# A change to a kernel

A Trainium2 kernel in raw Bass. Each change is traced through the code before it is run; then its result is given, and at the end why.

## The inputs

From the reference program:

~~~python
kernel_name = 'mk_conv_preact_d1_conv_nhwc256_78d74f'
_drawn_inputs = setup_inputs
def setup_inputs(seed: int = 0):
    np.random.seed(seed)
    _w = jnp.asarray
    def _rec_inputs():
        import jax
        import jax.numpy as jnp
        _gk = jax.random.key(seed)
        x = -0.0003929 + 0.9999 * jax.random.normal(jax.random.fold_in(_gk, 1), (1, 256, 256, 256), jnp.float32)
        return x
    x = _rec_inputs()
    def _L0_conv_setup():
        import jax, jax.numpy as jnp
        import numpy as np
        EPS = 1e-05
        def _to_heads(x, B, s, i, h, d):
            return jnp.transpose(x.reshape(B, s, i, h, d), (0, 2, 3, 1, 4))
        key = jax.random.key(seed)
        ks = jax.random.split(key, 8)
        B, s, i, c = (1, 256, 256, 256)
        h, d = (8, 32)
        m = jax.random.normal(ks[0], (B, s, i, c), dtype=jnp.float32)
        msa_mask = jnp.ones((B, s, i), dtype=jnp.float32)
        sc = 1.0 / np.sqrt(c)
        return {'m': m, 'msa_mask': msa_mask, 'ln_w': jnp.ones((c,), jnp.float32), 'ln_b': jnp.zeros((c,), jnp.float32), 'wq': jax.random.normal(ks[1], (h * d, c), jnp.float32) * sc, 'wk': jax.random.normal(ks[2], (h * d, c), jnp.float32) * sc, 'wv': jax.random.normal(ks[3], (h * d, c), jnp.float32) * sc, 'wg': jax.random.normal(ks[4], (h * d, c), jnp.float32) * sc, 'bg': jnp.zeros((h * d,), jnp.float32), 'wo': jax.random.normal(ks[5], (c, h * d), jnp.float32) * sc, 'bo': jnp.zeros((c,), jnp.float32)}
    _L0_conv_all = _L0_conv_setup()
    _L0_conv_in = {k: v for k, v in _L0_conv_all.items() if k in ('msa_mask', 'ln_w', 'ln_b', 'wq', 'wk', 'wv', 'wg', 'bg', 'wo', 'bo', )}
    del _L0_conv_all
    return {
        "x": x,
        "L0_conv_msa_mask": _L0_conv_in["msa_mask"],
        "L0_conv_ln_w": _L0_conv_in["ln_w"],
        "L0_conv_ln_b": _L0_conv_in["ln_b"],
        "L0_conv_wq": _L0_conv_in["wq"],
        "L0_conv_wk": _L0_conv_in["wk"],
        "L0_conv_wv": _L0_conv_in["wv"],
        "L0_conv_wg": _L0_conv_in["wg"],
        "L0_conv_bg": _L0_conv_in["bg"],
        "L0_conv_wo": _L0_conv_in["wo"],
        "L0_conv_bo": _L0_conv_in["bo"],
    }
def setup_inputs(seed=0):
    import zlib
    import numpy as np
    out = dict(_drawn_inputs(seed))
    spreads = {'L0_conv_ln_w': (1.0, 0.2),
     'L0_conv_ln_b': (0.0, 0.1),
     'L0_conv_bg': (0.0, 2.0),
     'L0_conv_bo': (0.0, 0.1)}
    factors = {}
    for name, (base, spread) in spreads.items():
        noise = np.random.default_rng([zlib.crc32(name.encode()), seed]).standard_normal(out[name].shape)
        drawn = base * np.exp(spread * noise) if base else spread * noise
        out[name] = jnp.asarray(drawn.astype(out[name].dtype))
    for name, factor in factors.items():
        out[name] = (out[name] * factor).astype(out[name].dtype)
    return out
~~~

## The kernel

This version passes the check below. Parts that the changes do not touch are left out, as marked.

~~~python
import concourse.bass as bass
from concourse import mybir
import numpy as np
from contextlib import ExitStack
F32 = mybir.dt.float32
F32R = mybir.dt.float32r
ALU = mybir.AluOpType
ACT = mybir.ActivationFunctionType
X = mybir.AxisListType.X
P = 128
HEAD_DIM = 32
GROUPS = 32
GN_EPS = 1e-5
LN_EPS = 1e-5
MASKED = -1e9
STAT_TOKENS = 32
MASK_ROW = 96
SHIFT_ROW = 97
ROWS_MAX = 97
ROWS_ALL = 99
BANK = {("zt", 0): 0, ("zt", 1): 1, ("q", 0): 1, ("q", 1): 0, ("k", 0): 1, ("k", 1): 0, ("v", 0): 1, ("v", 1): 0,
        ("g", 0): 1, ("g", 1): 0, ("out", 0): 1, ("out", 1): 0}
KINDS = ("zt", "q", "k", "v", "g", "out", "m")
PASSES = ((0, 0), (0, 1), (1, 0))
def build_msa(nc, x, mask, ln_w, ln_b, wq, wk, wv, wg, bg, wo, bo, out):
    _, S, I, C = x.shape
    HD = wq.shape[0]
    NQ = S // P
    NC = C // P
    NM = HD // P
    NH = HD // HEAD_DIM
    PAIRS = I // 2
    STAT_TILES = S * I // (P * STAT_TOKENS)
    GC = C // GROUPS
    MT = I // P
    assert (NQ, NC, NM, NH, MT) == (2, 2, 2, 8, 2) and PAIRS % 2 == 0 and PAIRS >= 6
    SCALE = float(HEAD_DIM) ** -0.5
    LAST = 2 * PAIRS - 1
# ... lines 39 to 41 left out
    mask_rows = nc.dram_tensor("mask_rows", [I, S], F32).ap()
    ones_rows = nc.dram_tensor("ones_rows", [P, 32], F32).ap()
    rsum_rows = [nc.dram_tensor(f"rsum_rows{b}", [P, P], F32).ap() for b in range(2)]
    ctx = ExitStack()
    with ctx:
        def sb(name, shape, dt=F32):
            return ctx.enter_context(nc.sbuf_tensor(name, shape, dt))
        def sem(name):
            return ctx.enter_context(nc.semaphore(name))
        ident = sb("ident", [P, P])
        mean_mat = sb("mean_mat", [P, P])
        minus_half = sb("minus_half", [P, 4])
# ... lines 54 to 75 left out
        TILE = STAT_TOKENS * C
        stack_at = nc.sbuf_base
        stack_home = sb("stack_home", [P, 4, NH * 2 * S])
        xs = nc.alloc_sbuf_tensor_at("xs", [P, 2, TILE], F32, offset=stack_at)
        STACK_BYTES = NH * 2 * S * 4
        qs = [nc.alloc_sbuf_tensor_at(f"qs{b}", [P, NH, 2 * S], F32R, offset=stack_at + b * STACK_BYTES) for b in range(2)]
        ks = [nc.alloc_sbuf_tensor_at(f"ks{b}", [P, NH, 2 * S], F32R, offset=stack_at + (2 + b) * STACK_BYTES)
              for b in range(2)]
        probs_at = nc.sbuf_base
        probs_home = sb("probs_home", [P, NM * NQ * 4 * S])
        probs = nc.alloc_sbuf_tensor_at("probs", [P, NM, NQ, 4, S], F32, offset=probs_at)
        w_nat = {n: nc.alloc_sbuf_tensor_at(f"w_nat_{n}", [P, NM, C], F32, offset=probs_at + i * NM * C * 4)
                 for i, n in enumerate("qkvgo")}
        w_tmp = nc.alloc_sbuf_tensor_at("w_tmp", [P, NM, C], F32, offset=probs_at + 5 * NM * C * 4)
        mask_bias = nc.alloc_sbuf_tensor_at("mask_bias", [P, NQ, I], F32, offset=probs_at + 6 * NM * C * 4)
# ... lines 91 to 94 left out
        STAGE_BYTES = NM * 2 * S * 4
        stage = {(n, part): nc.alloc_sbuf_tensor_at(f"stage_{n}{part}", [P, NM, 2 * S], F32R,
                                                    offset=stage_at + (2 * i + part) * STAGE_BYTES)
                 for i, n in enumerate("qk") for part in range(2)}
        gn_stats = nc.alloc_sbuf_tensor_at("gn_stats", [P, GROUPS, STAT_TILES, 6], F32, offset=stage_at)
        mask_t = nc.alloc_sbuf_tensor_at("mask_t", [P, MT, S], F32, offset=stage_at + 3 * STAGE_BYTES)
        key_sums = sb("key_sums", [P, NM, 4, S])
        xt = sb("xt", [P, NQ, 2, C])
        xb = sb("xb", [P, 2, NQ, 2, C])
        xn = sb("xn", [P, NQ * 2, C])
        row_stats = sb("row_stats", [P, NQ * 2, 6])
        row_mv = sb("row_mv", [P, NQ * 2, 2])
        row_rstd = sb("row_rstd", [P, NQ * 2])
        zt = [sb("zt_hi", [P, NC, 2 * S], F32R), sb("zt_lo", [P, NC, 2 * S], F32R)]
        vt = [sb(f"v{b}", [P, 2, NQ, HD]) for b in range(2)]
        gt = [sb(f"gt{b}", [P, NM, 2 * S]) for b in range(2)]
        neg_max = sb("neg_max", [P, NQ, NH])
        shift = sb("shift", [NH, 2, S], F32R)
        rsum = sb("rsum", [P, P])
        rsum_all = sb("rsum_all", [P, 2, NM, S])
        og_raw = sb("og_raw", [P, NM, S])
        og = sb("og", [P, NM, S])
        ogt = [[sb(f"og_hi{b}", [P, NM, S], F32R), sb(f"og_lo{b}", [P, NM, S], F32R)] for b in range(2)]
        psum = ctx.enter_context(nc.psum_tensor("psum", [P, 8, 512], F32))
        st_psum = psum[:, 0:2, :]
        sm_psum = psum[:, 2:4, :]
        o_psum = psum[:, 4, :]
        sum_psum = psum[:, 5, 0:P]
        m_psum = psum[0:NH, 5, P:P + S]
        job_psum = [psum[:, 6, :], psum[:, 7, :]]
        s_const = sem("s_const")
        s_consts_loaded = sem("s_consts_loaded")
        s_weights_loaded = sem("s_weights_loaded")
        s_stat_x = [sem(f"s_stat_x{b}") for b in range(2)]
        s_stat_used = sem("s_stat_used")
        s_dve = sem("s_dve")
        s_pool = sem("s_pool")
        s_w_folded = sem("s_w_folded")
        s_w_transposed = sem("s_w_transposed")
        s_mask_t = sem("s_mask_t")
        s_mask_stored = sem("s_mask_stored")
# ... lines 136 to 141 left out
        s_gn_var = sem("s_gn_var")
        s_setup = sem("s_setup")
        s_x = sem("s_x")
        s_xres = [sem(f"s_xres{b}") for b in range(2)]
        s_stored = [sem(f"s_stored{b}") for b in range(2)]
        s_xb = sem("s_xb")
        s_affine = sem("s_affine")
        s_row_stats_own = sem("s_row_stats_own")
        s_row_stats = sem("s_row_stats")
        s_row_rstd = sem("s_row_rstd")
        s_z = sem("s_z")
        s_filled = {k: sem(f"s_{k}_filled") for k in KINDS}
        s_hi = {k: sem(f"s_{k}_hi") for k in ("zt", "q", "k", "m")}
        s_drained = {k: sem(f"s_{k}_drained") for k in KINDS}
        s_stack = [[sem(f"s_stack{b}_{g}") for g in range(4)] for b in range(2)]
        s_mask_row = [sem(f"s_mask_row{b}") for b in range(2)]
        s_sm = [sem(f"s_sm{h}") for h in range(2)]
        s_max = [sem(f"s_max{h}") for h in range(2)]
        s_shift = sem("s_shift")
        s_shift_row = sem("s_shift_row")
        s_st = sem("s_st")
        s_exp = sem("s_exp")
        s_o = sem("s_o")
        s_sums = sem("s_sums")
        s_key_sums = sem("s_key_sums")
        s_rsum = sem("s_rsum")
        s_rsum_stored = sem("s_rsum_stored")
        s_rsum_loaded = sem("s_rsum_loaded")
        s_og_raw = sem("s_og_raw")
        s_og = sem("s_og")
        s_og_hi = sem("s_og_hi")
        s_og_lo = sem("s_og_lo")
        block = ctx.enter_context(nc.Block())
        def over_pairs(eng, body):
            body(0, 0, 0, True, 9)
            body(1, 0, 1, False, 9)
            with eng.Fori(0, PAIRS // 2 - 3) as u:
                body(2 * u + 2, u + 1, 0, False, 9)
                body(2 * u + 3, u + 1, 1, False, 9)
            body(PAIRS - 4, PAIRS // 2 - 2, 0, False, 3)
            body(PAIRS - 3, PAIRS // 2 - 2, 1, False, 2)
            body(PAIRS - 2, PAIRS // 2 - 1, 0, False, 1)
            body(PAIRS - 1, PAIRS // 2 - 1, 1, False, 0)
        @block.sync
        def _(sp):
# ... lines 187 to 191 left out
            sp.dma_start(bg_col[:, :], bg.rearrange("(m p) -> p m", p=P),
                         allow_slow_non_contiguous=True).then_inc(s_consts_loaded, 16)
            sp.dma_start(mask_bias[:, :, :], mask.rearrange("b (q p) i -> p (b q) i", p=P)).then_inc(s_consts_loaded, 16)
            for b in range(2):
# ... lines 196 to 203 left out
            def load_x(pair):
                sp.dma_start(xt[:, :, :, :], x_cols[:, :, bass.ds(2 * pair, 2), :]).then_inc(s_x, 16)
            def load_residual(pair, half, par):
                sp.dma_start(xb[:, par], x_cols[:, :, bass.ds(2 * pair, 2), :]).then_inc(s_xres[par], 16)
            def store_out(pair, par):
                sp.wait_ge(s_drained["out"], 2 * pair + 2)
                sp.dma_start(out_cols[:, :, bass.ds(2 * pair, 2), :], xb[:, par]).then_inc(s_stored[par], 16)
            def stack_q(pair, par):
                sp.wait_ge(s_drained["q"], 2 * pair + 2)
                for g in range(4):
                    for at, part in enumerate((0, 0, 1)):
                        dst = qs[par][32 * at:32 * at + 32, :, :].rearrange("p (m g) t -> p m g t", g=4)[:, :, g, :]
                        sp.dma_start(dst.bitcast(F32), stage["q", part][32 * g:32 * g + 32, :, :].bitcast(F32))\
                          .then_inc(s_stack[par][g], 16)
            def stack_k(pair, par, blocks):
                sp.wait_ge(s_drained["k"], 2 * pair + 2)
                for g in blocks:
                    for at, part in enumerate((0, 1, 0)):
                        dst = ks[par][32 * at:32 * at + 32, :, :].rearrange("p (m g) t -> p m g t", g=4)[:, :, g, :]
                        sp.dma_start(dst.bitcast(F32), stage["k", part][32 * g:32 * g + 32, :, :].bitcast(F32))\
                          .then_inc(s_stack[par][g], 16)
            def load_mask(pair, par):
                src = mask_rows[bass.ds(2 * pair, 2), :].rearrange("c s -> (c s)").partition_broadcast(NH).unsqueeze(0)
                sp.dma_start(ks[par][MASK_ROW:MASK_ROW + 1, :, :].bitcast(F32), src).then_inc(s_mask_row[par], 16)
            def load_rsum(c, b):
                sp.wait_ge(s_rsum_stored, 16 * (c + 1))
                src = rsum_rows[b].rearrange("(a j) q -> a (j q)", j=2 * NM)
                sp.dma_start(rsum_all[:, b].rearrange("p m s -> p (m s)"),
                             src.unsqueeze(1).to_broadcast([32, 4, NM * S])).then_inc(s_rsum_loaded, 16)
# ... lines 233 to 254 left out
            def body(pair, half, par, first, left):
                if not (isinstance(pair, int) and pair < 2):
                    store_out(pair - 2, par)
                if left >= 1:
                    stack_k(pair + 1, 1 - par, (0,))
                if not first:
                    load_rsum(2 * pair - 1, 1)
                if left >= 1:
                    stack_k(pair + 1, 1 - par, (1, 2, 3))
                sp.wait_ge(s_stored[par], 16 * half + 1)
                load_residual(pair, half, par)
                load_rsum(2 * pair, 0)
                if left >= 4:
                    sp.wait_ge(s_affine, 2 * pair + 7)
                    load_x(pair + 4)
                if left >= 2:
                    sp.wait_ge(s_drained["q"], 2 * pair + 6)
                    load_mask(pair + 2, par)
                    stack_q(pair + 2, par)
            over_pairs(sp, body)
            load_rsum(LAST, 1)
            store_out(PAIRS - 2, 0)
            store_out(PAIRS - 1, 1)
            sp.wait_ge(s_stored[0], 16 * (PAIRS // 2) + 1)
            sp.wait_ge(s_stored[1], 16 * (PAIRS // 2) + 1)
        @block.gpsimd
        def _(pool):
            chain = [0]
            def link(ins):
                chain[0] += 1
                ins.then_inc(s_pool, 1)
                pool.wait_ge(s_pool, chain[0])
            link(nc.gpsimd.memset(ident[:, :], 0.0))
            link(nc.gpsimd.affine_select(out=ident[:, :], in_=ident[:, :], compare_op=ALU.not_equal, fill=1.0,
                                         base=0, pattern=[[-1, P]], channel_multiplier=1))
            nc.gpsimd.memset(mean_mat[:, :], 1.0 / P).then_inc(s_stored[0], 1)
            nc.gpsimd.memset(ln_eps[:, :], LN_EPS).then_inc(s_stored[1], 1)
            nc.gpsimd.memset(ones_col[:, :], 1.0)
            link(nc.gpsimd.memset(pick[:, :, :], 0.0))
            for j in range(4):
                nc.gpsimd.memset(pick[:, j, :].rearrange("p (r k) -> p r k", k=4)[:, :, j:j + 1], 1.0)
            nc.gpsimd.memset(minus_one[:, :], -1.0)
            nc.gpsimd.memset(minus_half[:, :], -0.5).then_inc(s_const, 1)
            pool.wait_ge(s_gn_var, 1)
            link(nc.gpsimd.tensor_scalar(gn_var[:, :], gn_var[:, :], GN_EPS, None, ALU.add))
            nc.gpsimd.tensor_tensor(gn_rstd[:, :], gn_var[:, :],
                                    minus_half[:, 0:1].to_broadcast([P, GROUPS]), ALU.pow).then_inc(s_gn_rstd, 1)
            pool.wait_ge(s_gn_rows, 1)
            def scale_x(pair):
                pool.wait_ge(s_x, 16 * (pair + 1))
                if not (isinstance(pair, int) and pair == 0):
                    pool.wait_ge(s_filled["zt"], 2 * pair)
                rows = gn_scale_row[:, :].unsqueeze(1).to_broadcast([P, NQ * 2, C])
                nc.gpsimd.tensor_tensor(xn[:, :, :], xt[:, :, :, :].rearrange("p q i c -> p (q i) c"), rows, ALU.mult)\
                         .then_inc(s_affine, 1)
            def shift_x(pair):
                pool.wait_ge(s_affine, 2 * pair + 1)
                shifts = gn_shift_row[:, :].unsqueeze(1).to_broadcast([P, NQ * 2, C])
                nc.gpsimd.tensor_tensor(xn[:, :, :], xn[:, :, :], shifts, ALU.add).then_inc(s_affine, 1)
            def affine(pair):
                scale_x(pair)
                shift_x(pair)
            def make_rstd(pair):
                pool.wait_ge(s_row_stats, pair + 1)
                nc.gpsimd.tensor_tensor(row_rstd[:, :], row_mv[:, :, 1], ln_eps[:, :], ALU.add).then_inc(s_row_rstd, 1)
                nc.gpsimd.tensor_tensor(row_minus[:, :], row_mv[:, :, 0], minus_one[:, :], ALU.mult).then_inc(s_row_rstd, 1)
                pool.wait_ge(s_row_rstd, 3 * pair + 2)
                nc.gpsimd.tensor_tensor(row_rstd[:, :], row_rstd[:, :], minus_half[:, :], ALU.pow)\
                         .then_inc(s_row_rstd, 1)
            def make_z(pair):
                for r in range(NQ * 2):
                    last = nc.gpsimd.tensor_scalar(xn[:, r, :], xn[:, r, :], row_minus[:, r:r + 1], row_rstd[:, r:r + 1],
                                                   ALU.add, ALU.mult)
                last.then_inc(s_z, 1)
            def carry_rstd(pair):
                pool.wait_ge(s_row_rstd, 3 * pair + 3)
                nc.gpsimd.tensor_tensor(pool_carrier[:, :], minus_half[:, 0:1], minus_half[:, 0:1], ALU.mult)
            def add_bo(pair, half, par):
                pool.wait_ge(s_xres[par], 16 * (half + 1))
                rows = xb[:, par].rearrange("p q i c -> p (q i) c")
                nc.gpsimd.tensor_tensor(rows, rows, bo_row[:, :].unsqueeze(1).to_broadcast([P, NQ * 2, C]), ALU.add)\
                         .then_inc(s_xb, 1)
            def normalise(c, b):
                if not (isinstance(c, int) and c == 0):
                    pool.wait_ge(s_og_lo, c)
                pool.wait_ge(s_rsum_loaded, 16 * (c + 1))
                pool.wait_ge(s_og_raw, c + 1)
                nc.gpsimd.tensor_tensor(og[:, :, :], og_raw[:, :, :], rsum_all[:, b], ALU.mult).then_inc(s_og, 1)
            def og_lo(c, b):
                pool.wait_ge(s_og_hi, c + 1)
                nc.gpsimd.tensor_tensor(ogt[b][1][:, :, :], og[:, :, :], ogt[b][0][:, :, :].bitcast(F32), ALU.subtract)\
                         .then_inc(s_og_lo, 1)
            def add_keys(c, m):
                pool.wait_ge(s_exp, 4 * c + 2 * m + 2)
                if not (isinstance(c, int) and c == 0):
                    pool.wait_ge(s_sums, c)
                nc.gpsimd.tensor_tensor(key_sums[:, m, :, :], probs[:, m, 0, :, :], probs[:, m, 1, :, :], ALU.add)\
                         .then_inc(s_key_sums, 1)
# ... lines 353 to 358 left out
            def body(pair, half, par, first, left):
                if left >= 2:
                    make_rstd(pair + 2)
                    if first:
                        carry_rstd(pair + 2)
                    else:
                        pool.wait_ge(s_row_rstd, 3 * (pair + 2) + 3)
                if not first:
                    og_lo(2 * pair - 2, 0)
                if left >= 2:
                    make_z(pair + 2)
                add_keys(2 * pair, 0)
                add_keys(2 * pair, 1)
                if not first:
                    normalise(2 * pair - 1, 1)
                    og_lo(2 * pair - 1, 1)
                if left >= 3:
                    scale_x(pair + 3)
                    shift_x(pair + 3)
                add_keys(2 * pair + 1, 0)
                add_keys(2 * pair + 1, 1)
                normalise(2 * pair, 0)
                add_bo(pair, half, par)
# ... lines 382 to 386 left out
        def _(act):
            def drain_hi(kind, number, pair, par):
                psb = job_psum[BANK[kind, number]]
                act.wait_ge(s_filled[kind], 2 * pair + number + 1)
                if kind == "zt":
                    nc.scalar.activation(zt[0][:, number, :], psb, ACT.Copy).then_inc(s_hi["zt"], 1)
                elif kind in ("q", "k"):
                    nc.scalar.activation(stage[kind, 0][:, number, :], psb, ACT.Identity,
                                         bias=bias[kind][:, number:number + 1]).then_inc(s_hi[kind], 1)
                elif kind == "g":
                    if not (isinstance(pair, int) and pair < 2):
                        act.wait_ge(s_og_raw, 2 * pair - 2)
                    nc.scalar.activation(gt[par][:, number, :], psb, ACT.Tanh, bias=bias["g"][:, number:number + 1],
                                         scale=0.5).then_inc(s_drained["g"], 1)
            def exps(c, unit):
                act.wait_ge(s_st, 4 * c + unit + 1)
                if unit == 0 and not (isinstance(c, int) and c == 0):
                    act.wait_ge(s_sums, c)
                    act.wait_ge(s_key_sums, 2 * c)
                nc.scalar.activation(probs[:, unit // 2, unit % 2, :, :].rearrange("p g q -> p (g q)"),
                                     st_psum.rearrange("p b n -> p (b n)"), ACT.Exp).then_inc(s_exp, 1)
            def send_shift(c, col, par):
                for r, made in enumerate((s_hi["m"], s_shift)):
                    act.wait_ge(made, c + 1)
                    dst = qs[par][SHIFT_ROW + r:SHIFT_ROW + r + 1, :, col * S:(col + 1) * S].bitcast(F32)
                    act.dma_start(dst, shift[:, r, :].bitcast(F32)).then_inc(s_shift_row, 16)
            def store_rsum(c, b):
                act.wait_ge(s_rsum, c + 1)
                act.dma_start(rsum_rows[b], rsum[:, :]).then_inc(s_rsum_stored, 16)
            def og_hi(c, b):
                act.wait_ge(s_og, c + 1)
                nc.scalar.activation(ogt[b][0][:, :, :], og[:, :, :], ACT.Copy).then_inc(s_og_hi, 1)
            act.wait_ge(s_setup, 1)
            for kind, number, pair in [("zt", 0, 0), ("zt", 1, 0), ("q", 0, 0), ("q", 1, 0), ("k", 0, 0), ("k", 1, 0),
                                       ("g", 0, 0), ("g", 1, 0)]:
                drain_hi(kind, number, pair, 0)
            send_shift(0, 0, 0)
            for kind, number in [("zt", 0), ("zt", 1), ("q", 0), ("q", 1), ("k", 0), ("k", 1)]:
                if (kind, number) in (("q", 0), ("k", 0)):
                    for g in range(4):
                        act.wait_ge(s_stack[0][g], 96)
                drain_hi(kind, number, 1, 1)
            def body(pair, half, par, first, left):
                c = 2 * pair
                exps(c, 0)
                if not first:
                    og_hi(c - 2, 0)
                exps(c, 1)
                if not first:
                    store_rsum(c - 1, 1)
                exps(c, 2)
                if left >= 1:
                    drain_hi("g", 0, pair + 1, 1 - par)
                exps(c, 3)
                if left >= 1:
                    drain_hi("g", 1, pair + 1, 1 - par)
                send_shift(c + 1, 1, par)
                if not first:
                    og_hi(c - 1, 1)
                c = 2 * pair + 1
                if left >= 2:
                    drain_hi("zt", 0, pair + 2, par)
                exps(c, 0)
                if left >= 2:
                    drain_hi("zt", 1, pair + 2, par)
                store_rsum(c - 1, 0)
                exps(c, 1)
                if left >= 2:
                    drain_hi("q", 0, pair + 2, par)
                exps(c, 2)
                if left >= 2:
                    drain_hi("q", 1, pair + 2, par)
                exps(c, 3)
                if left >= 2:
                    drain_hi("k", 0, pair + 2, par)
                if left >= 1:
                    send_shift(c + 1, 0, 1 - par)
                if left >= 2:
                    drain_hi("k", 1, pair + 2, par)
# ... lines 466 to 470 left out
        def _(dve):
            chain = [0]
            def link(ins):
                chain[0] += 1
                ins.then_inc(s_dve, 1)
                dve.wait_ge(s_dve, chain[0])
# ... lines 477 to 486 left out
            link(nc.vector.tensor_tensor(bias["g"][:, :], bias["g"][:, :], bg_col[:, :], ALU.add))
            link(nc.vector.tensor_scalar(bias["g"][:, :], bias["g"][:, :], 0.5, None, ALU.mult))
            link(nc.vector.tensor_scalar(w_nat["o"][:, :, :], w_nat["o"][:, :, :], 0.5, None, ALU.mult))
            link(nc.vector.tensor_scalar(keep[:, :, :], mask_bias[:, :, :], 0.0, None, ALU.is_gt))
            nc.vector.tensor_scalar(mask_bias[:, :, :], keep[:, :, :], -MASKED, MASKED, ALU.mult, ALU.add).then_inc(s_w_folded, 1)
            for n, name in enumerate("qkvgo"):
                dve.wait_ge(s_w_transposed, n + 1)
                ps = psum[:, n, :].rearrange("p (k n) -> p k n", k=NC)
                link(nc.vector.tensor_copy(w_tmp[:, :, :], ps))
                link(nc.vector.tensor_copy(w_hi[name][:, :, :], w_tmp[:, :, :]))
                link(nc.vector.tensor_tensor(w_lo[name][:, :, :], w_tmp[:, :, :], w_hi[name][:, :, :].bitcast(F32), ALU.subtract))
            dve.wait_ge(s_w_transposed, 6)
            nc.vector.tensor_copy(mask_t[:, :, :], psum[:, 5, 0:MT * S].rearrange("p (a s) -> p a s", a=MT)).then_inc(s_mask_t, 1)
            dve.wait_ge(s_w_transposed, 7)
            nc.vector.tensor_copy(bv_row[:, :], psum[:, 6, 0:HD])
            def stat_tile(b, j, h):
                dve.wait_ge(s_stat_x[b], 16 * (h + 1))
                for g in range(GROUPS):
                    src = xs[:, b, :].rearrange("p (n c) -> p n c", c=C)[:, :, g * GC:(g + 1) * GC]
                    dst = gn_stats[:, g, bass.ds(j, 1), :].rearrange("p a s -> p (a s)")
                    last = nc.vector.bn_stats(dst, src)
                last.then_inc(s_stat_used, 1)
# ... lines 509 to 515 left out
            dve.wait_ge(s_gn_summed, 1)
            link(nc.vector.tensor_copy(gn_mean[:, :], psum[:, 6, 0:GROUPS]))
            link(nc.vector.tensor_tensor(gn_dev[:, :], gn_part[:, :, 0], gn_mean[:, :], ALU.subtract))
            link(nc.vector.tensor_tensor(gn_dev[:, :], gn_dev[:, :], gn_dev[:, :], ALU.mult))
            nc.vector.tensor_tensor(gn_dev[:, :], gn_dev[:, :], gn_part[:, :, 1], ALU.add).then_inc(s_gn_partial, 1)
            dve.wait_ge(s_gn_summed, 2)
            nc.vector.tensor_copy(gn_var[:, :], psum[:, 7, 0:GROUPS]).then_inc(s_gn_var, 1)
            dve.wait_ge(s_gn_rstd, 1)
            link(nc.vector.tensor_tensor(gn_shift[:, :], gn_mean[:, :], gn_rstd[:, :], ALU.mult))
            link(nc.vector.tensor_scalar(gn_shift[:, :], gn_shift[:, :], -1.0, None, ALU.mult))
            link(nc.vector.tensor_copy(gn_scale_row[:, :].rearrange("p (g c) -> p g c", c=GC),
                                       gn_rstd[:, :].unsqueeze(2).to_broadcast([P, GROUPS, GC])))
            link(nc.vector.tensor_copy(gn_shift_row[:, :].rearrange("p (g c) -> p g c", c=GC),
                                       gn_shift[:, :].unsqueeze(2).to_broadcast([P, GROUPS, GC])))
            nc.vector.memset(row_rstd[:, 0:1], 0.0).then_inc(s_gn_rows, 1)
            nc.vector.memset(row_mv[:, 0, 0:1], 0.0).then_inc(s_setup, 1)
            def row_statistics(pair):
                dve.wait_ge(s_affine, 2 * pair + 2)
                for r in range(NQ * 2):
                    last = nc.vector.bn_stats(row_stats[:, r, :], xn[:, r, :])
                last.then_inc(s_row_stats_own, 1)
            def row_aggregate(pair):
                dve.wait_ge(s_row_stats_own, pair + 1)
                nc.vector.memset(wait_carrier[:, :], 0.0)
                for r in range(NQ * 2):
                    last = nc.vector.bn_aggr(row_mv[:, r, :], row_stats[:, r, :])
                last.then_inc(s_row_stats, 1)
            def maxes(c, unit):
                for h in range(2):
                    dve.wait_ge(s_sm[h], 4 * c + unit + 1)
                    nc.vector.tensor_reduce(neg_max[:, :, unit + 4 * h], sm_psum[:, h, :].rearrange("p (q k) -> p q k", q=NQ),
                                            X, ALU.max, negate=True).then_inc(s_max[h], 1)
            def split_shift(c):
                dve.wait_ge(s_filled["m"], c + 1)
                if not (isinstance(c, int) and c == 0):
                    dve.wait_ge(s_shift_row, 32 * c)
                nc.vector.tensor_copy(shift[:, 0, :], m_psum).then_inc(s_hi["m"], 1)
                dve.wait_ge(s_hi["m"], c + 1)
                nc.vector.tensor_tensor(shift[:, 1, :], m_psum, shift[:, 0, :].bitcast(F32), ALU.subtract)\
                         .then_inc(s_shift, 1)
            def drain(kind, number, pair, par):
                psb = job_psum[BANK[kind, number]]
                if kind == "zt":
                    dve.wait_ge(s_hi["zt"], 2 * pair + number + 1)
                    nc.vector.tensor_tensor(zt[1][:, number, :], psb, zt[0][:, number, :].bitcast(F32), ALU.subtract)\
                             .then_inc(s_drained["zt"], 1)
                elif kind in ("q", "k"):
                    dve.wait_ge(s_hi[kind], 2 * pair + number + 1)
                    nc.vector.scalar_tensor_tensor(stage[kind, 1][:, number, :], psb, bias[kind][:, number:number + 1],
                                                   stage[kind, 0][:, number, :].bitcast(F32), ALU.add, ALU.subtract)\
                             .then_inc(s_drained[kind], 1)
                elif kind == "v":
                    dve.wait_ge(s_filled["v"], 2 * pair + number + 1)
                    nc.vector.tensor_tensor(vt[par][:, number, :, :], psb.rearrange("p (t d) -> p t d", t=NQ),
                                            bv_row[:, :].unsqueeze(1).to_broadcast([P, NQ, HD]), ALU.add)\
                             .then_inc(s_drained["v"], 1)
                elif kind == "out":
                    dve.wait_ge(s_filled["out"], 2 * pair + number + 1)
                    dve.wait_ge(s_xb, pair + 1)
                    for q in range(NQ):
                        dst = xb[:, par, q, number, :]
                        mask_col = keep[:, q, bass.ds(2 * pair + number, 1)]
                        last = nc.vector.scalar_tensor_tensor(dst, psb[:, q * C:(q + 1) * C], mask_col, dst,
                                                              ALU.mult, ALU.add)
                    last.then_inc(s_drained["out"], 1)
            def reciprocal(c):
                dve.wait_ge(s_sums, c + 1)
                if not (isinstance(c, int) and c == 0):
                    dve.wait_ge(s_rsum_stored, 16 * c)
                nc.vector.reciprocal(rsum[:, :], sum_psum).then_inc(s_rsum, 1)
            def gate(c, col, pair, par):
                dve.wait_ge(s_drained["g"], 2 * pair + 2)
                dve.wait_ge(s_o, c + 1)
                if not (isinstance(c, int) and c == 0):
                    dve.wait_ge(s_og, c)
                nc.vector.scalar_tensor_tensor(og_raw[:, :, :], gt[par][:, :, col * S:(col + 1) * S], 1.0,
                                               o_psum.rearrange("p (m q) -> p m q", m=NM), ALU.add, ALU.mult)\
                         .then_inc(s_og_raw, 1)
            for pair in range(2):
                row_statistics(pair)
                row_aggregate(pair)
            for kind, number in [("zt", 0), ("zt", 1), ("q", 0), ("q", 1), ("k", 0), ("k", 1), ("v", 0), ("v", 1)]:
                if (kind, number) == ("k", 0):
                    dve.wait_ge(s_mask_stored, 16)
# ... lines 600 to 607 left out
            def body(pair, half, par, first, left):
                c = 2 * pair
                maxes(c + 1, 0)
                if left >= 1:
                    if not first:
                        drain("k", 1, pair + 1, 1 - par)
                    drain("v", 0, pair + 1, 1 - par)
                maxes(c + 1, 1)
                if not first:
                    reciprocal(c - 1)
                maxes(c + 1, 2)
                if left >= 1:
                    drain("v", 1, pair + 1, 1 - par)
                if not first:
                    gate(c - 1, 1, pair - 1, 1 - par)
                maxes(c + 1, 3)
                split_shift(c + 1)
                if not first:
                    drain("out", 0, pair - 1, 1 - par)
                c = 2 * pair + 1
                reciprocal(c - 1)
                if left >= 2:
                    drain("zt", 0, pair + 2, par)
                if left >= 1:
                    maxes(c + 1, 0)
                if left >= 2:
                    drain("zt", 1, pair + 2, par)
                if left >= 1:
                    maxes(c + 1, 1)
                if not first:
                    drain("out", 1, pair - 1, 1 - par)
                if left >= 1:
                    maxes(c + 1, 2)
                if left >= 2:
                    drain("q", 0, pair + 2, par)
                if left >= 1:
                    maxes(c + 1, 3)
                gate(c - 1, 0, pair, par)
                if left >= 1:
                    split_shift(c + 1)
                if left >= 2:
                    drain("q", 1, pair + 2, par)
                    drain("k", 0, pair + 2, par)
                if left >= 3:
                    row_statistics(pair + 3)
                    row_aggregate(pair + 3)
# ... lines 654 to 659 left out
        def _(pe):
            pe.wait_ge(s_const, 1)
            pe.wait_ge(s_w_folded, 1)
            for n, name in enumerate("qkvgo"):
                for k in range(NC):
# ... lines 665 to 676 left out
            last.then_inc(s_w_transposed, 1)
            pe.wait_ge(s_gn_partial, 1)
            nc.tensor.matmul(psum[:, 6, 0:GROUPS], mean_mat[:, :], gn_part[:, :, 0], start=True, stop=True)\
                     .then_inc(s_gn_summed, 1)
            pe.wait_ge(s_gn_partial, 2)
            nc.tensor.matmul(psum[:, 7, 0:GROUPS], mean_mat[:, :], gn_dev[:, :], start=True, stop=True)\
                     .then_inc(s_gn_summed, 1)
            held = {}
            def run_job(kind, number, pair, dp, par):
                at = pair + dp
                bank = BANK[kind, number]
                if bank in held:
                    k0, n0, d0 = held[bank]
                    pe.wait_ge(s_drained[k0], 2 * (pair + d0) + n0 + 1)
                held[bank] = (kind, number, dp)
                ps = job_psum[bank]
                if kind == "zt":
                    pe.wait_ge(s_z, at + 1)
                    for i in range(2):
                        for q in range(NQ):
                            last = nc.tensor.transpose(ps[:, i * S + q * P:i * S + (q + 1) * P],
                                                       xn[:, 2 * q + i, number * P:(number + 1) * P], ident[:, :])
                elif kind in ("q", "k", "g"):
                    pe.wait_ge(s_drained["zt"], 2 * at + 2)
                    n = 0
                    for c in range(NC):
                        for a, b in PASSES:
                            w = (w_hi, w_lo)[a][kind]
                            last = nc.tensor.matmul(ps, w[:, c, number * P:(number + 1) * P], zt[b][:, c, :],
                                                    start=(n == 0), stop=(n == 5))
                            n += 1
                elif kind == "v":
                    pe.wait_ge(s_drained["zt"], 2 * at + 2)
                    for q in range(NQ):
                        n = 0
                        for c in range(NC):
                            for a, b in PASSES:
                                w = (w_hi, w_lo)[b]["v"]
                                lhs = zt[a][:, c, number * S + q * P:number * S + (q + 1) * P]
                                last = nc.tensor.matmul(ps[:, q * HD:(q + 1) * HD], lhs, w[:, c, :],
                                                        start=(n == 0), stop=(n == 5))
                                n += 1
                elif kind == "out":
                    pe.wait_ge(s_og_lo, 2 * at + number + 1)
                    for q in range(NQ):
                        n = 0
                        for m in range(NM):
                            for a, b in PASSES:
                                w = (w_hi, w_lo)[b]["o"]
                                last = nc.tensor.matmul(ps[:, q * C:(q + 1) * C], ogt[number][a][:, m, q * P:(q + 1) * P],
                                                        w[:, m, :], start=(n == 0), stop=(n == 5))
                                n += 1
                last.then_inc(s_filled[kind], 1)
            def run_shift(c):
                pe.wait_ge(s_max[0], 4 * c + 4)
                pe.wait_ge(s_max[1], 4 * c + 4)
                if not (isinstance(c, int) and c < 2):
                    pe.wait_ge(s_rsum, c - 1)
                for q in range(NQ):
                    last = nc.tensor.transpose(m_psum[:, q * P:(q + 1) * P], neg_max[:, q, :], ident[:, :])
                last.then_inc(s_filled["m"], 1)
            def run_sm(c, col, half, par, unit):
                if col == 0:
                    for g in ((0,), (1, 2, 3), (), ())[unit]:
                        pe.wait_ge(s_stack[par][g], 96 * (half + 1))
                    if unit == 0:
                        pe.wait_ge(s_mask_row[par], 16 * (half + 1))
                for h in range(2):
                    head = unit + 4 * h
                    if not (isinstance(c, int) and c == 0 and unit == 0):
                        pe.wait_ge(s_max[h], 4 * c + unit)
                    for q in range(NQ):
                        last = nc.tensor.matmul(sm_psum[:, h, q * S:(q + 1) * S],
                                                qs[par][0:ROWS_MAX, head, col * S + q * P:col * S + (q + 1) * P],
                                                ks[par][0:ROWS_MAX, head, col * S:(col + 1) * S], start=True, stop=True)
                    last.then_inc(s_sm[h], 1)
            def run_st(c, col, par, unit):
                m, k = unit // 2, unit % 2
                if not (isinstance(c, int) and c == 0 and unit == 0):
                    pe.wait_ge(s_exp, 4 * c + unit)
                if unit == 0:
                    pe.wait_ge(s_shift_row, 32 * (c + 1))
                for g in range(4):
                    last = nc.tensor.matmul(st_psum[:, g // 2, (g % 2) * S:(g % 2 + 1) * S],
                                            ks[par][0:ROWS_ALL, 4 * m + g, col * S + k * P:col * S + (k + 1) * P],
                                            qs[par][0:ROWS_ALL, 4 * m + g, col * S:(col + 1) * S], start=True, stop=True)
                last.then_inc(s_st, 1)
            def run_weighted(c, col, pair, par):
                if not (isinstance(c, int) and c == 0):
                    pe.wait_ge(s_og_raw, c)
                pe.wait_ge(s_exp, 4 * c + 4)
                pe.wait_ge(s_drained["v"], 2 * pair + col + 1)
                for m in range(NM):
                    for k in range(NQ):
                        for g in range(4):
                            h = m * P + g * HEAD_DIM
                            last = nc.tensor.matmul(o_psum[32 * g:32 * g + 32, m * S:(m + 1) * S],
                                                    vt[par][:, col, k, h:h + HEAD_DIM], probs[:, m, k, g, :],
                                                    start=(k == 0), stop=(k == 1))
                last.then_inc(s_o, 1)
            def run_sums(c, more):
                if not (isinstance(c, int) and c == 0):
                    pe.wait_ge(s_rsum, c)
                if more:
                    pe.wait_ge(s_shift, c + 2)
                for m in range(NM):
                    pe.wait_ge(s_key_sums, 2 * c + m + 1)
                    for q in range(NQ):
                        for g in range(4):
                            last = nc.tensor.matmul(sum_psum[32 * g:32 * g + 32, :], pick[:, 2 * m + q, :],
                                                    key_sums[:, m, g, q * P:(q + 1) * P],
                                                    start=(m == 0 and q == 0), stop=(m == 1 and q == 1))
                last.then_inc(s_sums, 1)
            for kind, number in [("zt", 0), ("zt", 1), ("q", 0), ("q", 1), ("k", 0), ("k", 1),
                                 ("v", 0), ("v", 1), ("g", 0), ("g", 1)]:
                run_job(kind, number, 0, 0, 0)
            for unit in range(4):
                run_sm(0, 0, 0, 0, unit)
            run_shift(0)
            for kind, number in [("zt", 0), ("zt", 1), ("q", 0), ("q", 1), ("k", 0), ("k", 1)]:
                run_job(kind, number, 0, 1, 0)
            def body(pair, half, par, first, left):
                c = 2 * pair
                for unit, (kind, number) in enumerate([("v", 0), ("v", 1), ("g", 0), ("g", 1)]):
                    run_sm(c + 1, 1, half, par, unit)
                    run_st(c, 0, par, unit)
                    if left >= 1:
                        run_job(kind, number, pair, 1, par)
                run_shift(c + 1)
                if not first:
                    run_job("out", 0, pair, -1, par)
                run_weighted(c, 0, pair, par)
                run_sums(c, True)
                c = 2 * pair + 1
                next_half = half if par == 0 else half + 1
                if left >= 2:
                    run_job("zt", 0, pair, 2, par)
                    run_job("zt", 1, pair, 2, par)
                run_st(c, 1, par, 0)
                if left >= 1:
                    run_sm(c + 1, 0, next_half, 1 - par, 0)
                if not first:
                    run_job("out", 1, pair, -1, par)
                run_st(c, 1, par, 1)
                if left >= 1:
                    run_sm(c + 1, 0, next_half, 1 - par, 1)
                if left >= 2:
                    run_job("q", 0, pair, 2, par)
                if left >= 1:
                    run_sm(c + 1, 0, next_half, 1 - par, 2)
                run_st(c, 1, par, 2)
                if left >= 2:
                    run_job("q", 1, pair, 2, par)
                if left >= 1:
                    run_sm(c + 1, 0, next_half, 1 - par, 3)
                run_st(c, 1, par, 3)
                if left >= 2:
                    run_job("k", 0, pair, 2, par)
                if left >= 1:
                    run_shift(c + 1)
                run_weighted(c, 1, pair, par)
                run_sums(c, left >= 1)
                if left >= 2:
                    run_job("k", 1, pair, 2, par)
                for b, (k0, n0, d0) in list(held.items()):
                    held[b] = (k0, n0, d0 - 1)
            over_pairs(pe, body)
            run_job("out", 0, PAIRS, -1, 0)
            run_job("out", 1, PAIRS, -1, 0)
_INS = ["x", "L0_conv_msa_mask", "L0_conv_ln_w", "L0_conv_ln_b", "L0_conv_wq", "L0_conv_wk", "L0_conv_wv",
        "L0_conv_wg", "L0_conv_bg", "L0_conv_wo", "L0_conv_bo"]
def kernel(**inputs):
    import numpy as _np
    import concourse.bacc as _bacc
# ... lines 851 to 854 left out
    for name in _INS:
        a = _np.ascontiguousarray(inputs[name])
        arrays[f"in_{name}_dram"] = a
        args.append(nc.dram_tensor(f"in_{name}_dram", a.shape, _mybir.dt.from_np(a.dtype), kind="ExternalInput").ap())
    shape = arrays["in_x_dram"].shape
    args.append(nc.dram_tensor("out_0_dram", shape, _mybir.dt.float32, kind="ExternalOutput").ap())
# ... lines 861 to 864 left out
~~~

## The check

Each version is built for the chip and then run in the instruction-level simulator with its race detector on. The run must end, and the outputs must be finite and agree with the reference within bounds. A version can fail by a data race, a semaphore race, a deadlock, NaN or inf, wrong values, a read of memory that it has not written, or a refusal by the build. The simulator fills memory that was never written with NaN and refuses most reads of bytes that still belong to an earlier tile. The race detector takes semaphore waits and drains, with what follows from them, as order. Queue order serves between TensorE's matmuls and transposes, except in the row-tile case below; on another engine it does not order a compute instruction's write after an earlier compute instruction's read, whatever the distance. It also counts as data races, when nothing orders them, two engines on one PSUM bank and 32-partition quadrant, reads included; two matmuls from different row tiles of one tiling mode into one bank and quadrant; and two Pool instructions in which different Q7 cores both read or both write the same 16 partitions, the cores being counted from each operand's start partition. A wait on an engine's compute instruction covers its earlier compute instructions. Most reads of SBUF or PSUM bytes last written under another tensor's name are refused, padding included.

## Change 1, to the kernel above

~~~diff
--- before.py
+++ after.py
@@ -14,13 +14,14 @@
 LN_EPS = 1e-5
 MASKED = -1e9
 STAT_TOKENS = 32
+SQUARE = 32
 MASK_ROW = 96
 SHIFT_ROW = 97
 ROWS_MAX = 97
 ROWS_ALL = 99
 BANK = {("zt", 0): 0, ("zt", 1): 1, ("q", 0): 1, ("q", 1): 0, ("k", 0): 1, ("k", 1): 0, ("v", 0): 1, ("v", 1): 0,
         ("g", 0): 1, ("g", 1): 0, ("out", 0): 1, ("out", 1): 0}
-KINDS = ("zt", "q", "k", "v", "g", "out", "m")
+KINDS = ("zt", "q", "k", "v", "g", "out")
 PASSES = ((0, 0), (0, 1), (1, 0))
 def build_msa(nc, x, mask, ln_w, ln_b, wq, wk, wv, wg, bg, wo, bo, out):
     _, S, I, C = x.shape
@@ -108,7 +109,8 @@
         zt = [sb("zt_hi", [P, NC, 2 * S], F32R), sb("zt_lo", [P, NC, 2 * S], F32R)]
         vt = [sb(f"v{b}", [P, 2, NQ, HD]) for b in range(2)]
         gt = [sb(f"gt{b}", [P, NM, 2 * S]) for b in range(2)]
-        neg_max = sb("neg_max", [P, NQ, NH])
+        neg_max = sb("neg_max", [P, NQ, SQUARE])
+        shift_rows = sb("shift_rows", [SQUARE, S])
         shift = sb("shift", [NH, 2, S], F32R)
         rsum = sb("rsum", [P, P])
         rsum_all = sb("rsum_all", [P, 2, NM, S])
@@ -120,7 +122,6 @@
         sm_psum = psum[:, 2:4, :]
         o_psum = psum[:, 4, :]
         sum_psum = psum[:, 5, 0:P]
-        m_psum = psum[0:NH, 5, P:P + S]
         job_psum = [psum[:, 6, :], psum[:, 7, :]]
         s_const = sem("s_const")
         s_consts_loaded = sem("s_consts_loaded")
@@ -151,12 +152,13 @@
         s_row_rstd = sem("s_row_rstd")
         s_z = sem("s_z")
         s_filled = {k: sem(f"s_{k}_filled") for k in KINDS}
-        s_hi = {k: sem(f"s_{k}_hi") for k in ("zt", "q", "k", "m")}
+        s_hi = {k: sem(f"s_{k}_hi") for k in ("zt", "q", "k", "shift")}
         s_drained = {k: sem(f"s_{k}_drained") for k in KINDS}
         s_stack = [[sem(f"s_stack{b}_{g}") for g in range(4)] for b in range(2)]
         s_mask_row = [sem(f"s_mask_row{b}") for b in range(2)]
         s_sm = [sem(f"s_sm{h}") for h in range(2)]
         s_max = [sem(f"s_max{h}") for h in range(2)]
+        s_shift_turned = sem("s_shift_turned")
         s_shift = sem("s_shift")
         s_shift_row = sem("s_shift_row")
         s_st = sem("s_st")
@@ -406,7 +408,7 @@
                 nc.scalar.activation(probs[:, unit // 2, unit % 2, :, :].rearrange("p g q -> p (g q)"),
                                      st_psum.rearrange("p b n -> p (b n)"), ACT.Exp).then_inc(s_exp, 1)
             def send_shift(c, col, par):
-                for r, made in enumerate((s_hi["m"], s_shift)):
+                for r, made in enumerate((s_hi["shift"], s_shift)):
                     act.wait_ge(made, c + 1)
                     dst = qs[par][SHIFT_ROW + r:SHIFT_ROW + r + 1, :, col * S:(col + 1) * S].bitcast(F32)
                     act.dma_start(dst, shift[:, r, :].bitcast(F32)).then_inc(s_shift_row, 16)
@@ -528,6 +530,7 @@
             link(nc.vector.tensor_copy(gn_shift_row[:, :].rearrange("p (g c) -> p g c", c=GC),
                                        gn_shift[:, :].unsqueeze(2).to_broadcast([P, GROUPS, GC])))
             nc.vector.memset(row_rstd[:, 0:1], 0.0).then_inc(s_gn_rows, 1)
+            link(nc.vector.memset(neg_max[:, :, :], 0.0))
             nc.vector.memset(row_mv[:, 0, 0:1], 0.0).then_inc(s_setup, 1)
             def row_statistics(pair):
                 dve.wait_ge(s_affine, 2 * pair + 2)
@@ -546,12 +549,18 @@
                     nc.vector.tensor_reduce(neg_max[:, :, unit + 4 * h], sm_psum[:, h, :].rearrange("p (q k) -> p q k", q=NQ),
                                             X, ALU.max, negate=True).then_inc(s_max[h], 1)
             def split_shift(c):
-                dve.wait_ge(s_filled["m"], c + 1)
+                for h in range(2):
+                    dve.wait_ge(s_max[h], 4 * c + 4)
+                for b in range(P // SQUARE):
+                    last = nc.vector.transpose(shift_rows[:, :].rearrange("h (q b t) -> h b q t", q=NQ, t=SQUARE)[:, b, :, :],
+                                               neg_max[SQUARE * b:SQUARE * (b + 1), :, :])
+                last.then_inc(s_shift_turned, 1)
                 if not (isinstance(c, int) and c == 0):
                     dve.wait_ge(s_shift_row, 32 * c)
-                nc.vector.tensor_copy(shift[:, 0, :], m_psum).then_inc(s_hi["m"], 1)
-                dve.wait_ge(s_hi["m"], c + 1)
-                nc.vector.tensor_tensor(shift[:, 1, :], m_psum, shift[:, 0, :].bitcast(F32), ALU.subtract)\
+                dve.wait_ge(s_shift_turned, c + 1)
+                nc.vector.tensor_copy(shift[:, 0, :], shift_rows[0:NH, :]).then_inc(s_hi["shift"], 1)
+                dve.wait_ge(s_hi["shift"], c + 1)
+                nc.vector.tensor_tensor(shift[:, 1, :], shift_rows[0:NH, :], shift[:, 0, :].bitcast(F32), ALU.subtract)\
                          .then_inc(s_shift, 1)
             def drain(kind, number, pair, par):
                 psb = job_psum[BANK[kind, number]]
@@ -727,14 +736,6 @@
                                                         w[:, m, :], start=(n == 0), stop=(n == 5))
                                 n += 1
                 last.then_inc(s_filled[kind], 1)
-            def run_shift(c):
-                pe.wait_ge(s_max[0], 4 * c + 4)
-                pe.wait_ge(s_max[1], 4 * c + 4)
-                if not (isinstance(c, int) and c < 2):
-                    pe.wait_ge(s_rsum, c - 1)
-                for q in range(NQ):
-                    last = nc.tensor.transpose(m_psum[:, q * P:(q + 1) * P], neg_max[:, q, :], ident[:, :])
-                last.then_inc(s_filled["m"], 1)
             def run_sm(c, col, half, par, unit):
                 if col == 0:
                     for g in ((0,), (1, 2, 3), (), ())[unit]:
@@ -774,11 +775,9 @@
                                                     vt[par][:, col, k, h:h + HEAD_DIM], probs[:, m, k, g, :],
                                                     start=(k == 0), stop=(k == 1))
                 last.then_inc(s_o, 1)
-            def run_sums(c, more):
+            def run_sums(c):
                 if not (isinstance(c, int) and c == 0):
                     pe.wait_ge(s_rsum, c)
-                if more:
-                    pe.wait_ge(s_shift, c + 2)
                 for m in range(NM):
                     pe.wait_ge(s_key_sums, 2 * c + m + 1)
                     for q in range(NQ):
@@ -792,7 +791,6 @@
                 run_job(kind, number, 0, 0, 0)
             for unit in range(4):
                 run_sm(0, 0, 0, 0, unit)
-            run_shift(0)
             for kind, number in [("zt", 0), ("zt", 1), ("q", 0), ("q", 1), ("k", 0), ("k", 1)]:
                 run_job(kind, number, 0, 1, 0)
             def body(pair, half, par, first, left):
@@ -802,11 +800,10 @@
                     run_st(c, 0, par, unit)
                     if left >= 1:
                         run_job(kind, number, pair, 1, par)
-                run_shift(c + 1)
                 if not first:
                     run_job("out", 0, pair, -1, par)
                 run_weighted(c, 0, pair, par)
-                run_sums(c, True)
+                run_sums(c)
                 c = 2 * pair + 1
                 next_half = half if par == 0 else half + 1
                 if left >= 2:
@@ -832,10 +829,8 @@
                 run_st(c, 1, par, 3)
                 if left >= 2:
                     run_job("k", 0, pair, 2, par)
-                if left >= 1:
-                    run_shift(c + 1)
                 run_weighted(c, 1, pair, par)
-                run_sums(c, left >= 1)
+                run_sums(c)
                 if left >= 2:
                     run_job("k", 1, pair, 2, par)
                 for b, (k0, n0, d0) in list(held.items()):
~~~

### Trace

1. The hunks, in diff order.
- Constants: `SQUARE = 32` is added and "m" leaves `KINDS`, so the filled and drained semaphores for "m" disappear.
- Buffers: `neg_max` grows from [128,2,8] to [128,2,32], and `shift_rows` [32,256] F32 is new.
- PSUM: `m_psum` (bank 5, columns 128..383, partitions 0..7) is removed.
- Semaphores: `s_hi["m"]` becomes `s_hi["shift"]`, and `s_shift_turned` is new. `send_shift` follows the rename.
- DVE setup: a linked memset of all of `neg_max`.
- `split_shift`: waits on `s_max`, runs four DVE transposes into `shift_rows`, then copies and subtracts from `shift_rows`.
- PE: `run_shift` and its three calls are gone. `run_sums` loses `pe.wait_ge(s_shift, c + 2)`.

2. Space. `neg_max` gains 192 bytes per partition and `shift_rows` takes 1024. The large printed buffers (64 KiB stack, 16 KiB probs, 16 KiB stage and the rest) with about 20 KiB of split weights come to roughly 190 KiB against about 208 KiB. No space problem is visible, though some allocations are left out.

3. Is the transpose geometry right? For block b the input is `neg_max[32b:32b+32, :, :]`, 32 partitions by (2,32). The output view `"h (q b t) -> h b q t"` at b is [32,2,32], with element (h,q,t) at column 128q+32b+t. The Vector engine turns 32×32 blocks independently, so that element gets neg_max[32b+t, q, h]. This is what the old PE transpose put at column q*128+p. Rows 0..7 hold the heads; rows 8..31 hold zeros from the memset. Both operands are in SBUF, fp32, starting on quadrant boundaries, with one tensor input. The Trainium skill does not say whether the builder takes the 3-D pattern; nothing printed refuses it.

4. Is everything in `neg_max` written before it is read? The linked memset waits on its own `s_dve` count, and `maxes` comes later. Columns 0..7 are filled by units 0..3 with `unit + 4 * h`. The transposes wait `s_max[h] >= 4c+4`, which for c=0 is 4, after all four units. Closed.

5. Hazards among DVE instructions. The transposes of c read `neg_max`, and `maxes(c+1, 0)` overwrites it. `dve.wait_ge(s_shift_turned, c + 1)` lies between them and covers all four transposes. The next transposes overwrite `shift_rows`, last read by the subtract that increments `s_shift`. The wait on `s_shift_row` comes after the transposes, so it cannot help. However, the waits `s_max[h] >= 4(c+1)+4` are met by reductions issued after that subtract on DVE, and a wait on an instruction covers the earlier ones. Closed by the `s_max` waits. `shift` itself is protected against the DMA reads by `s_shift_row >= 32c`.

6. Bank 5. Only `sum_psum` remains. `run_sums(c)` waits `s_rsum >= c` before overwriting, and `reciprocal(c)` waits `s_sums`. For c=0, the DVE read of bank 5 during setup precedes the zt drains in DVE order, and PE waits for those before the q job. With `m_psum` gone, the dropped `s_shift` wait had guarded only DVE reads of this bank. Closed.

7. What did the removed `run_shift` order for other units? It incremented `s_filled["m"]` on PE, and `split_shift` waited for it on DVE. That wait therefore covered every earlier PE instruction. Take the second half of pair 0: c=1, par=0. The PE order is now: `run_st(1,1,0,2)`, job q1 of pair 2, `run_sm(2,0,0,1,3)`, `run_st(1,1,0,3)`, job k0. Before the change `run_shift(2)` followed job k0.

8. Who overwrites what `run_st(1,1,0,3)` reads? It reads `qs[0][0:99, 4..7, 256:512]` and `ks[0][0:99, 4..7, 384:512]`. On SP, body 0 does `sp.wait_ge(s_drained["q"], 2 * pair + 6)`, value 6, then `load_mask(2, 0)` into row 96 of `ks[0]` and `stack_q(2, 0)` into rows 0..95 of `qs[0]`. The sixth increment of `s_drained["q"]` is `drain("q", 1, 2, 0)` on DVE. Does that increment still follow `run_st(1,1,0,3)`?

9. DVE order before that drain is `maxes(2, 3)`, `gate(0, 0, 0, 0)`, `split_shift(2)`, `drain("q", 1, ...)`. Formerly `split_shift(2)` waited `s_filled["m"] >= 3`, from `run_shift(2)`, which stood after `run_st(1,1,0,3)`. Now it waits `s_max >= 12`, met by `maxes(2, 3)`. That reduction waits `s_sm[h] >= 12`, from `run_sm(2,...,3)`, which PE issues just before `run_st(1,1,0,3)`. The coverage stops one PE block short.

10. Other routes into the drain or the DMA.
- `drain("q", 1)` waits `s_hi["q"] >= 6`; ACT issues that activation after `exps(1, 2)`, which needs only `s_st >= 7`. `run_st(1,1,0,3)` is the eighth increment, consumed by `exps(1, 3)` afterwards.
- `gate(0, ...)` waits `s_o >= 1`, an earlier PE product.
- `s_shift_row >= 64` belongs to `send_shift(1, ...)`, issued in ACT's first half.
- SP's other waits in body 0 are `s_stored`, `s_rsum_stored >= 16` (ACT's store of c=0, before `exps(1, 1)`), and `s_affine >= 7`. The latter is Pool's `scale_x(3)`, placed before `add_keys(1, 0)`, and waits for `s_filled["zt"] >= 6`.
- The `stack_k(1, ...)` waits concern k of pair 1.
None reaches `s_st >= 8`.

11. So the SP DMAs into `qs[0]` and row 96 of `ks[0]` have no ordering after the PE reads of `run_st(1,1,0,3)`. The addresses overlap: `stack_q` writes all heads and both columns, with heads 4..7 and column 1 still to be read. A middle trip, pair p with c=2p+1, gives the same: the drain count 2p+6 implies `run_sm(c+1, ..., 3)` but not `s_st = 4c+4`. The last trip with `left >= 2` is PAIRS-3, with the same order. The later pairs issue no `stack_q`.

12. Is unit 2 covered? `run_st(1,1,0,2)` precedes job q1 on PE, so the drain covers it; only unit 3 is exposed. The overwrite of `ks` rows 0..95 comes in the next body through `stack_k`, which waits the k1 drain. PE issues that job after `run_weighted`, later than unit 3, so it is safe.

13. Deadlock: the removed waits only loosen PE and DVE, and the new DVE waits are on its own earlier issues. The left-out DVE lines before the loop presumably hold the c=0 calls; nothing printed still names "m".

14. Weighing. Arithmetic, geometry and self-hazards look sound. The missing order between `run_st(c, 1, par, 3)` and `load_mask`/`stack_q` for pair+2 exists on every schedule, from pair 0 on, as a write after read across queues. Actual timing might keep the values right, but the race detector goes by order. A data race is the forecast, with a build refusal of the transpose pattern a small alternative.

Verdict before the run: it fails with a data race (chance of passing: 7 in 100).

### Result

The version failed with a data race.

~~~text
RaceCondition: Single-core race (core 0)
WRITE(ks0_52) without proper synchronization with prior op READ(ks0_52) which is PE instruction #293, but this WRITE is only synchronized with PE instructions through #292. The current op is SDMA packets on HWDGE queue of SP (qSPDynamicHW) engines 0,1,2,3,4,5,6,7 (#89 on engine 0).
Prior Instruction I-3488 :  PE Matmult wait:S[s_exp]>=7 out=[dt.float32@psum_set:[[4096, 128], [1, 256]]] in=[dt.float32r@qs0_50_set+2304:[[4096, 99], [1, 256]], dt.float32r@ks0_52_set+2432:[[4096, 99], [1, 128]]] start_tensor_calc=True stop_tensor_calc=True tile_size=(128, 128) tile_position=(0, 0) 
Current Instruction I-191 :  SP DMACopy wait:S[s_q_drained]>=6 out=[dt.float32@ks0_52_set+393216:[[4096, 1], [512, 8], [1, 512]]] in=[dt.float32@mask_rows_set+1024:[[1, 1], [0, 8], [1, 512]]] queue=qSPDynamicHW mode=Copy oob_is_err=True cce_op=AluOpType.bypass single_packet=False ant_dge_precooked=False  update:S[s_mask_row0]+=16
~~~

## Trying a fix

Steps 9 to 11 found it: PE #293 is `run_st(1,1,0,3)` reading `ks[0]`. The SP write from `load_mask(2, 0)` waits only for `s_q_drained>=6`, covering PE through #292. Both SP writers, `load_mask` and `stack_q`, need `s_st >= 8 * pair + 8`; one wait before them serves both.

~~~diff
--- before.py
+++ after.py
@@ -272,4 +272,5 @@
                 if left >= 2:
                     sp.wait_ge(s_drained["q"], 2 * pair + 6)
+                    sp.wait_ge(s_st, 8 * pair + 8)
                     load_mask(pair + 2, par)
                     stack_q(pair + 2, par)
~~~

With c = 2 * pair + 1, the fourth `run_st` raises `s_st` to 4c + 4 = 8 * pair + 8, so the wait covers every read of both stacks for that pair. Its prerequisites were sent by SP earlier, and the old `run_shift` route already required this matmul, so no deadlock is expected. The next `s_st` increment follows the counted ones through `s_exp`. The remaining risk is another lost order or the transpose pattern. Chance of passing: 88 in 100.

The patched version passed the check.

The run confirms that waiting for the pair's last `run_st` orders both `load_mask` and `stack_q`, without a deadlock or further race in the simulator; the patched version was not run on a chip. It cures the fault and keeps the transpose on the Vector engine. The overlap of these DMAs with unit 3 that it gives up was unsafe. What SP issues after them, such as the next trip's `store_out`, now stands behind the same wait, though `store_out` does not write the stacks. `stack_q` keeps its `s_drained["q"]` wait for its source.

## Why change 1 failed

By the check's terms, a DMA write needs a semaphore path after another engine's earlier read. In the kernel before the change, `run_shift(2)` signalled `s_filled["m"]` after unit 3, and `split_shift(2)` waited for it ahead of the q drain. On a chip no order holds either, though `exps(1, 2)`, which releases unit 3, precedes the q drain on ACT. Whether the DMA would overtake the reads was not run.

The trace in hindsight. The forecast was right, and by the reported cause. Steps 9 and 10 decided it, and both hold. Step 8 named both `load_mask` and `stack_q`; the message reports the former, and the latter stands behind the same wait.

The pass settles step 3's doubt whether the builder takes the 3-D transpose, and step 2's rough space sum with its left-out allocations. Step 13 rested partly on left-out DVE lines. The trace named no second fault, and the run of the patched version showed none.

To carry over. When a step moves from one engine to another and its semaphore goes, list what that wait also ordered: here a DMA refill relied, through a DVE drain, on the removed PE transpose coming after the last reads of the stacked operands.
